# A change to a kernel

A Trainium2 kernel in Tile for eight cores. Each change is traced through the code before it is run; then its result is given, and at the end why.

## The inputs

From the reference program:

~~~python
kernel_name = 'mk_decoder_preln_d1_seqx_r4_62aa09'
~~~

The reference program's inputs, by name, type and shape, before any split over the cores:

~~~text
x: bfloat16 [16, 256, 512]
ctx_2048: bfloat16 [16, 256, 512]
L0_attn_w_down_q: bfloat16 [384, 512]
L0_attn_b_down_q: bfloat16 [384]
L0_attn_w_up_q: bfloat16 [512, 384]
L0_attn_b_up_q: bfloat16 [512]
L0_attn_w_down_kv: bfloat16 [128, 512]
L0_attn_b_down_kv: bfloat16 [128]
L0_attn_w_up_k: bfloat16 [512, 128]
L0_attn_b_up_k: bfloat16 [512]
L0_attn_w_up_v: bfloat16 [512, 128]
L0_attn_b_up_v: bfloat16 [512]
L0_attn_wq_r: bfloat16 [512, 384]
L0_attn_bq_r: bfloat16 [512]
L0_attn_wk_r: bfloat16 [512, 128]
L0_attn_bk_r: bfloat16 [512]
L0_attn_wo: bfloat16 [512, 512]
L0_attn_bo: bfloat16 [512]
L0_xattn_ssm_kernel: bfloat16 [32, 512]
L0_xattn_D: bfloat16 [32]
L0_ffn_router_w: bfloat16 [512, 16]
L0_ffn_gate_w: bfloat16 [16, 512, 192]
L0_ffn_up_w: bfloat16 [16, 512, 192]
L0_ffn_down_w: bfloat16 [16, 192, 512]
~~~

## The kernel

This version passes the check below.

~~~python
import numpy as np
from contextlib import ExitStack
import concourse.bass as bass
import concourse.tile as tile
from concourse import mybir
from concourse.libnrt import PhysicalAddress, logical_to_physical_core_id
from concourse.replica_groups import get_dma_mask_from_physical
F32 = mybir.dt.float32
F32R = mybir.dt.float32r
BF = mybir.dt.bfloat16
I32 = mybir.dt.int32
U32 = mybir.dt.uint32
AF = mybir.ActivationFunctionType
ALU = mybir.AluOpType
AX = mybir.AxisListType
P = 128
D = 512
NT = 4
NE = 16
FF = 192
CAP = 256
SL = 64
ROW = 258
BIG = 1 << 20
def input_shard_spec():
    b = ("core_a", "core_b", "hbm")
    return {"x": (b, None, None), "ctx_2048": (b, None, None)}
def _rope_tables():
    exps = np.arange(0, 4, 2, dtype=np.float64)
    tn = (1.0 / (10000.0**exps / 512.0)).astype(np.float32)
    ang = np.outer(np.arange(256, dtype=np.float32), tn).astype(np.float32).astype(np.float64)
    cos, sin = np.cos(ang), np.sin(ang)
    tab = np.zeros((64, 256), np.float32)
    for f in range(4):
        i = f // 2
        tab[f] = cos[:, i] - 1.0
        tab[32 + f] = (-sin[:, i]) if f % 2 == 0 else sin[:, i]
    return tab
def kernel(tc, ins, outs):
    import ml_dtypes
    nc = tc.nc
    out = outs[0]
    PE, V, A, G, S = nc.tensor, nc.vector, nc.scalar, nc.gpsimd, nc.sync
    eye = np.eye(P, dtype=np.float32)
    sel = np.zeros((P, P), np.float32)
    psel = np.zeros((P, P), np.float32)
    for c in range(4):
        sel[c, c] = 1.0
        sel[32 + c, c] = 1.0
        psel[c, c] = 1.0
        psel[c ^ 1, 32 + c] = 1.0
    upper = np.triu(np.ones((P, P), np.float32), 1)
    s4 = np.zeros((P, 4), np.float32)
    for j in range(4):
        for g in range(4):
            s4[32 * j + g, g] = 1.0
    iota16 = np.tile(np.arange(NE, dtype=np.float32), (P, 1))
    cst = np.concatenate([eye, psel, sel, upper, s4, iota16, iota16 * CAP], axis=1)
    NC = cst.shape[1]
    cdram = nc.inline_tensor(np.ascontiguousarray(cst.astype(ml_dtypes.bfloat16)), name="consts")
    rdram = nc.inline_tensor(_rope_tables(), name="ropetab")
    tokid = np.full((P, 9), BIG, np.int32)
    for t in range(NT):
        for k in range(2):
            tokid[:, 2 * t + k] = k * 256 + (t % 2) * P + np.arange(P)
    tdram = nc.inline_tensor(tokid, name="tokid")
    kscr = nc.dram_tensor("kscr", [32, 640], BF)
    xd = [nc.dram_tensor(f"xdisp{b}", [NE * CAP, ROW], F32) for b in range(2)]
    rd = [nc.dram_tensor(f"rret{b}", [512, D], BF) for b in range(2)]
    scat = {}
    def scatter(key, *a, **kw):
        ins_ = G.indirect_dma_start(*a, **kw)
        for o in scat.setdefault(key, []):
            tc.declare_no_dep(ins_.ins, o.ins, reason="distinct rows")
        scat[key].append(ins_)
    es = ExitStack()
    pc = es.enter_context(tc.tile_pool(name="pc", bufs=1))
    pw = es.enter_context(tc.tile_pool(name="pw", bufs=2))
    ar = es.enter_context(tc.tile_pool(name="arena", bufs=1))
    pp = es.enter_context(tc.tile_pool(name="pp", bufs=4, space=bass.MemoryType.PSUM))
    pp_es = ExitStack()
    ps2 = pp_es.enter_context(tc.tile_pool(name="ps2", bufs=2, space=bass.MemoryType.PSUM))
    def bank(dt=F32, shape=(P, 512)):
        return pp.tile(list(shape), dt, name="bank", tag="bank")
    R1, R2, R3 = 0, 65 * 1024 + 512, 112 * 1024
    cur = {}
    def at(region, shape, dt, name, off=None, bufs=1):
        n = int(np.prod(shape[1:])) * mybir.dt.size(dt)
        if off is not None:
            cur[region] = off
        o = cur.get(region, 0)
        cur[region] = o + -(-n // 32) * 32 * bufs
        return ar.tile(list(shape), dt, name=name, tag=name, offset=region + o, bufs=bufs)
    A.preload_act_table_set("natural_log_exp_and_others")
    xb = at(R1, (P, NT, D), BF, "xb")
    xv = ins["x"][:, :, :].rearrange("b (s p) d -> p (b s) d", p=P)
    S.dma_start(xb[:, 0:2, :], xv[:, 0:2, :])
    C = pc.tile([P, NC], BF, name="C")
    A.dma_start(C[:], cdram[:, :])
    S.dma_start(xb[:, 2:4, :], xv[:, 2:4, :])
    eyeB, pselB, selB, upB = C[:, 0:128], C[:, 128:256], C[:, 256:384], C[:, 384:512]
    W = {}
    def load_nat(name, rows, cols, region=R1):
        t = at(region, (P, rows // P, cols), BF, "n_" + name)
        S.dma_start(t[:], ins["L0_attn_" + name][:, :].rearrange("(r p) c -> p r c", p=P))
        W[name] = t
    load_nat("w_down_q", 384, 512)
    load_nat("w_down_kv", 128, 512)
    kn = pc.tile([32, 640], BF, name="kn")
    G.memset(kn[:], 0.0)
    S.dma_start(kn[:, 127:639], ins["L0_xattn_ssm_kernel"][:, :])
    dn = pc.tile([32, 1], BF, name="dn")
    S.dma_start(dn[:], ins["L0_xattn_D"][:].rearrange("(p o) -> p o", o=1))
    cx = at(R1, (P, NT, D), BF, "cx")
    S.dma_start(cx[:], ins["ctx_2048"][:, :, :].rearrange("b (s p) d -> p (b s) d", p=P))
    bT = pc.tile([20, P], BF, name="bT")
    r0 = 0
    for name, n in (("b_down_q", 3), ("b_down_kv", 1), ("b_up_q", 4), ("bq_r", 4), ("b_up_k", 4), ("bk_r", 4)):
        S.dma_start(bT[r0 : r0 + n, :], ins["L0_attn_" + name][:].rearrange("(r p) -> r p", p=P))
        r0 += n
    load_nat("w_up_k", 512, 128)
    load_nat("wk_r", 512, 128)
    load_nat("w_up_q", 512, 384)
    load_nat("wq_r", 512, 384)
    tab = pc.tile([64, 256], F32, name="tab")
    S.dma_start(tab[:], rdram[:, :])
    brow = pc.tile([1, 2, D], BF, name="brow")
    S.dma_start(brow[:, 0, :], ins["L0_attn_b_up_v"][:].rearrange("(o d) -> o d", o=1))
    S.dma_start(brow[:, 1, :], ins["L0_attn_bo"][:].rearrange("(o d) -> o d", o=1))
    load_nat("w_up_v", 512, 128)
    tok = pc.tile([P, 9], I32, name="tok")
    S.dma_start(tok[:], tdram[:, :])
    rwB = pc.tile([P, 4, NE], BF, name="rwB")
    S.dma_start(rwB[:], ins["L0_ffn_router_w"][:, :].rearrange("(k p) e -> p k e", p=P))
    load_nat("wo", 512, 512)
    epsT = pc.tile([P, 1], F32, name="epsT")
    V.memset(epsT[:], 1e-5)
    oneB = pc.tile([P, P], BF, name="oneB")
    V.memset(oneB[:], 1.0)
    eyeF = pc.tile([P, P], F32, name="eyeF")
    V.tensor_copy(eyeF[:], eyeB)
    io16 = pc.tile([P, 2 * NE], F32, name="io16")
    G.tensor_copy(io16[:], C[:, 516 : 516 + 2 * NE])
    ioC = io16[:, NE : 2 * NE]
    selR = pc.tile([P, P], F32R, name="selR")
    G.tensor_copy(selR[:], selB)
    seltR = at(R2, (P, 4, P), F32R, "seltR")
    for g in range(4):
        G.tensor_copy(seltR[:, g, :], C[:, 512 + g : 513 + g].to_broadcast([P, P]))
    rw = pc.tile([P, 4, NE], F32R, name="rw")
    G.tensor_copy(rw[:], rwB[:])
    def ln_stats(src):
        st = pw.tile([P, 6], F32, name="st", tag="st", bufs=4)
        V.bn_stats(st[:], src)
        mv = pw.tile([P, 2], F32, name="mv", tag="mv", bufs=4)
        V.bn_aggr(mv[:], st[:])
        rs = pw.tile([P, 2], F32, name="rs", tag="rs", bufs=4)
        A.activation(rs[:, 1:2], mv[:, 1:2], AF.Ln, bias=epsT[:, 0:1])
        A.activation(rs[:, 0:1], rs[:, 1:2], AF.Exp, scale=-0.5)
        return mv[:, 0:1], rs[:, 0:1]
    xnT = at(R1, (P, 4, 512), F32R, "xnT")
    mvs = pc.tile([P, NT, 2], F32, name="mvs")
    rss = pc.tile([P, 2, NT], F32, name="rss")
    for t0 in range(0, NT, 2):
        for t in range(t0, t0 + 2):
            st = pw.tile([P, 6], F32, name="st", tag="st", bufs=4)
            V.bn_stats(st[:], xb[:, t, :])
            V.bn_aggr(mvs[:, t, :], st[:])
        A.activation(rss[:, 1, t0 : t0 + 2], mvs[:, t0 : t0 + 2, 1], AF.Ln, bias=epsT[:, 0:1])
        A.activation(rss[:, 0, t0 : t0 + 2], rss[:, 1, t0 : t0 + 2], AF.Exp, scale=-0.5)
    for t in range(NT):
        mean, rstd = mvs[:, t, 0:1], rss[:, 0, t : t + 1]
        xn = at(R1, (P, D), F32, "xn", bufs=2) if t == 0 else ar.tile([P, D], F32, name="xn", tag="xn", bufs=2, offset=xn_off)
        if t == 0:
            xn_off = R1 + cur[R1] - 2 * 2048
        V.tensor_scalar(xn[:], xb[:, t, :], mean, rstd, op0=ALU.subtract, op1=ALU.mult)
        tp = bank()
        for k in range(4):
            PE.transpose(tp[:, 128 * k : 128 * k + 128], xn[:, 128 * k : 128 * k + 128], eyeF[:])
        A.copy(xnT[:, :, 128 * t : 128 * t + 128], tp[:].rearrange("p (k c) -> p k c", k=4))
    evi = [0]
    def evac(dst, src):
        evi[0] += 1
        if evi[0] % 2:
            V.tensor_copy(dst, src)
        else:
            A.copy(dst, src)
    def wtrans(names, cblks, rblks, dt, name, region=R1):
        T = at(region, (P, cblks, rblks * P), dt, name)
        for cb in range(cblks):
            b_ = bank()
            for r in range(rblks):
                for i, n in enumerate(names):
                    PE.matmul(
                        b_[:, P * r : P * r + P],
                        lhsT=W[n][:, r, P * cb : P * cb + P],
                        rhs=eyeB,
                        start=(i == 0),
                        stop=(i == len(names) - 1),
                    )
            evac(T[:, cb, :], b_[:, : rblks * P])
        return T
    def wrope(n, cblks, name):
        T = at(R1, (P, cblks, P), F32R, name)
        b_ = bank()
        for cb in range(cblks):
            PE.matmul(b_[:, P * cb : P * cb + P], lhsT=W[n][:, 0, P * cb : P * cb + P], rhs=pselB, start=True, stop=True)
        evac(T[:].rearrange("p a b -> p (a b)"), b_[:, : cblks * P])
        return T
    WdqT = wtrans(["w_down_q"], 4, 3, F32R, "WdqT")
    WdkvT = wtrans(["w_down_kv"], 4, 1, F32R, "WdkvT")
    bP = pc.tile([P, 24], F32, name="bP")
    b_ = bank()
    PE.matmul(b_[:, 0:20], lhsT=bT[:], rhs=C[0:20, 0:20], start=True, stop=True)
    V.tensor_copy(bP[:, 0:20], b_[:, 0:20])
    bdq, bdkv = bP[:, 0:3], bP[:, 3:4]
    bq = pc.tile([P, 4], F32, name="bq")
    V.tensor_add(bq[:], bP[:, 4:8], bP[:, 8:12])
    bk = pc.tile([P, 4], F32, name="bk")
    V.tensor_add(bk[:], bP[:, 12:16], bP[:, 16:20])
    brB = pc.tile([P, 2], BF, name="brB")
    V.tensor_copy(brB[:, 0:1], bP[:, 8:9])
    V.tensor_copy(brB[:, 1:2], bP[:, 16:17])
    b_ = bank()
    PE.matmul(b_[:, 0:2], lhsT=pselB, rhs=brB[:], start=True, stop=True)
    rb = pc.tile([P, 2], F32, name="rb")
    V.tensor_copy(rb[:], b_[:, 0:2])
    V.tensor_add(kn[:, 127:128], kn[:, 127:128], dn[:])
    S.dma_start(kscr[:, :], kn[:])
    ckT = at(R1, (P, 512), F32R, "ckT")
    b_ = bank()
    for k in range(4):
        PE.matmul(b_[:], lhsT=WdkvT[:, k, :], rhs=xnT[:, k, :], start=(k == 0), stop=(k == 3))
    A.activation(ckT[:], b_[:], AF.Identity, bias=bdkv[:, 0:1])
    cqT = at(R1, (P, 3, 512), F32R, "cqT")
    for m in range(3):
        b_ = bank()
        for k in range(4):
            PE.matmul(b_[:], lhsT=WdqT[:, k, P * m : P * m + P], rhs=xnT[:, k, :], start=(k == 0), stop=(k == 3))
        A.activation(cqT[:, m, :], b_[:], AF.Identity, bias=bdq[:, m : m + 1])
    y = at(R3, (P, 4, 32, 2, 40), BF, "y")
    cw = at(R3, (P, 4, 32, 2, 12), BF, "cw")
    for t in range(NT):
        b, hh = t // 2, t % 2
        cr = pw.tile([P, D], BF, name="cr", tag="cr")
        G.tensor_copy(cr[:], cx[:, t, ::-1])
        tb = bank(BF, (P, 4, 16, 8))
        for k in range(4):
            PE.transpose(
                tb[:, k, :, :].rearrange("p a b -> p (a b)"), cr[:, P * (3 - k) : P * (3 - k) + P], eyeB
            )
        A.copy(cw[:, :, 16 * hh : 16 * hh + 16, b, 0:8], tb[:])
        A.copy(cw[:, :, 16 * hh : 16 * hh + 16, b, 8:12], tb[:, :, :, 0:4])
    Toff = cur[R3]
    cur[R3] += 3 * 4096
    kvoff = cur[R3]
    cur[R3] += 2 * 5120
    conv_state = {}
    def conv_load(hq):
        T = ar.tile([P, 4, 512], BF, name="T", tag="T", bufs=3, offset=R3 + Toff)
        S.dma_start(T[:], bass.AP(kscr, 640 * 4 * hq, [[1, P], [640, 4], [1, 512]]))
        conv_state[("T", hq)] = T
    def conv_kv(ho):
        kv = ar.tile([P, 4, 8, 2, 5, 8], BF, name="kv", tag="kv", bufs=2, offset=R3 + kvoff)
        c8 = cw[:, :, 8 * ho : 8 * ho + 8, :, :].rearrange("p m h b i -> p m (h b) i")
        for d in range(5):
            G.tensor_mul(
                kv[:, :, :, :, d, :].rearrange("p m h b i -> p m (h b) i"), c8[:, :, :, 0:8], c8[:, :, :, d : d + 8]
            )
        conv_state[("kv", ho)] = kv
    def conv_head(h, use_act):
        T, kv = conv_state[("T", h // 4)], conv_state[("kv", h // 8)]
        b_ = bank(F32, (P, 4, 80))
        for d in range(4):
            PE.matmul(
                b_[:, d:4, :],
                lhsT=T[:, h % 4, P * d : P * d + P],
                rhs=kv[:, 0 : 4 - d, h % 8, :, :, :].rearrange("p m b d i -> p m (b d i)"),
                start=(d == 0),
                stop=(d == 3),
                skip_group_check=True,
            )
        dst = y[:, :, h, :, :].rearrange("p l b c -> p l (b c)")
        if use_act:
            A.copy(dst, b_[:])
        else:
            V.tensor_copy(dst, b_[:])
    for hq in range(3):
        conv_load(hq)
    conv_kv(0)
    conv_kv(1)
    WkT = wtrans(["w_up_k", "wk_r"], 1, 4, F32R, "WkT")
    WrkT = wrope("wk_r", 1, "WrkT")
    WqT = wtrans(["w_up_q", "wq_r"], 3, 4, F32R, "WqT")
    WrqT = wrope("wq_r", 3, "WrqT")
    WvT = wtrans(["w_up_v"], 1, 4, F32R, "WvT")
    rt = ar.tile([64, 2, 512], F32R, name="rt", tag="rt", offset=xn_off)
    def up(WT, WrT, src, nk, bias, rbc, ri, name):
        T = at(R2, (P, 4, 512), F32R, name)
        ab = bank()
        for k in range(nk):
            PE.matmul(ab[:], lhsT=WrT[:, k, :], rhs=src(k), start=(k == 0), stop=(k == nk - 1))
        for b in range(2):
            V.scalar_tensor_tensor(
                rt[:, ri, 256 * b : 256 * b + 256],
                ab[0:64, 256 * b : 256 * b + 256],
                rbc[0:64, :],
                tab[:],
                op0=ALU.add,
                op1=ALU.mult,
            )
        for g in (1, 2, 3, 0):
            b_ = bank()
            for k in range(nk):
                PE.matmul(
                    b_[:],
                    lhsT=WT[:, k, P * g : P * g + P],
                    rhs=src(k),
                    start=(k == 0),
                    stop=(k == nk - 1 and g > 0),
                )
            if g == 0:
                PE.matmul(b_[:], lhsT=selR[0:64, :], rhs=rt[:, ri, :], start=False, stop=True)
            A.activation(T[:, g, :], b_[:], AF.Identity, bias=bias[:, g : g + 1])
        return T
    kT = up(WkT, WrkT, lambda k: ckT[:], 1, bk, rb[:, 1:2], 0, "kT")
    qT = up(WqT, WrqT, lambda k: cqT[:, k, :], 3, bq, rb[:, 0:1], 1, "qT")
    vS = at(R2, (P, NT, D), BF, "vS")
    att_off = cur[R2]
    bvR = pc.tile([1, D], F32R, name="bvR")
    V.tensor_copy(bvR[:], brow[:, 0, :])
    oneR = pc.tile([1, P], F32R, name="oneR")
    V.tensor_copy(oneR[:], oneB[0:1, :])
    for t in range(NT):
        b_ = bank()
        PE.matmul(b_[:], lhsT=ckT[:, P * t : P * t + P], rhs=WvT[:, 0, :], start=True, stop=False)
        PE.matmul(b_[:], lhsT=oneR[:], rhs=bvR[:], start=False, stop=True)
        evac(vS[:, t, :], b_[:])
    cur[R2] = 38 * 1024
    woT = wtrans(["wo"], 4, 4, BF, "woT", region=R2)
    x1 = pc.tile([P, NT, D], F32, name="x1")
    for t in range(NT):
        G.tensor_copy(x1[:, t, :], xb[:, t, :])
    aT = at(R2, (P, 4, 512), BF, "aT")
    cur[R2] = att_off
    scale = 1.0 / np.sqrt(32.0)
    mx = at(R2, (P, 2, 2, P), F32, "mx")
    V.memset(mx[:], 0.0)
    nm = at(R2, (P, 512), F32R, "nm")
    pToff = R2 + cur[R2]
    cur[R2] += 3 * 4096
    def att_scores(b, g):
        for jh in range(2):
            s_ = ps2.tile([P, 2, 512], F32, name="s_", tag="s_")
            for qh in range(2):
                for jj in range(2):
                    j = 2 * jh + jj
                    PE.matmul(
                        s_[:, jj, 256 * qh : 256 * qh + 256],
                        lhsT=qT[32 * j : 32 * j + 32, g, 256 * b + P * qh : 256 * b + P * qh + P],
                        rhs=kT[32 * j : 32 * j + 32, g, 256 * b : 256 * b + 256],
                        start=True,
                        stop=True,
                    )
            V.reduce_max(
                mx[:, b, :, :].rearrange("p q (j g) -> p j q g", j=4)[:, 2 * jh : 2 * jh + 2, :, g],
                s_[:].rearrange("p j (q k) -> p j q k", q=2),
                axis=AX.X,
            )
    def att_max(b):
        b_ = bank()
        for qh in range(2):
            PE.transpose(b_[:, P * qh : P * qh + P], mx[:, b, qh, :], eyeF[:])
        A.mul(nm[:, 256 * b : 256 * b + 256], b_[:, :256], -1.0)
    def att_exp(b, g):
        pT = ar.tile([P, 4, 2, 256], BF, name="pT", tag="pT", bufs=3, offset=pToff)
        for jh in range(2):
            s_ = ps2.tile([P, 2, 512], F32, name="s_", tag="s_")
            for kb in range(2):
                for jj in range(2):
                    j = 2 * jh + jj
                    o_ = s_[:, jj, 256 * kb : 256 * kb + 256]
                    PE.matmul(
                        o_,
                        lhsT=kT[32 * j : 32 * j + 32, g, 256 * b + P * kb : 256 * b + P * kb + P],
                        rhs=qT[32 * j : 32 * j + 32, g, 256 * b : 256 * b + 256],
                        start=True,
                        stop=False,
                    )
                    PE.matmul(
                        o_,
                        lhsT=seltR[32 * j : 32 * j + 32, g, :],
                        rhs=nm[32 * j : 32 * j + 32, 256 * b : 256 * b + 256],
                        start=False,
                        stop=True,
                    )
            A.activation(
                pT[:, 2 * jh : 2 * jh + 2, :, :].rearrange("p j k q -> p j (k q)"), s_[:], AF.Exp, scale=float(scale)
            )
        return pT
    def att_pv(b, g, pT):
        o_ = bank()
        for den in range(2):
            for kb in range(2):
                for j in range(4):
                    h = 4 * g + j
                    PE.matmul(
                        o_[32 * j : 32 * j + 32, 256 * den : 256 * den + 256],
                        lhsT=oneB[:, 0:32] if den else vS[:, 2 * b + kb, 32 * h : 32 * h + 32],
                        rhs=pT[:, j, kb, :],
                        start=(kb == 0),
                        stop=(kb == 1),
                    )
        rc = pw.tile([P, 256], F32, name="rc", tag="rc")
        A.activation(rc[:], o_[:, 256:512], AF.Ln)
        A.activation(rc[:], rc[:], AF.Exp, scale=-1.0)
        V.tensor_mul(aT[:, g, 256 * b : 256 * b + 256], o_[:, 0:256], rc[:])
    qw = pc.tile([P, 4, NT, 16, 12], BF, name="qw")
    def proj(t):
        b_ = bank()
        for g in range(4):
            PE.matmul(b_[:], lhsT=aT[:, g, P * t : P * t + P], rhs=woT[:, g, :], start=(g == 0), stop=False)
        PE.matmul(b_[:], lhsT=oneB[0:1, :], rhs=brow[:, 1, :], start=False, stop=True)
        V.tensor_add(x1[:, t, :], b_[:], x1[:, t, :])
        mean, rstd = ln_stats(x1[:, t, :])
        qx = pw.tile([P, D], BF, name="qx", tag="qx")
        V.tensor_scalar(qx[:], x1[:, t, :], mean, rstd, op0=ALU.subtract, op1=ALU.mult)
        tb = bank(BF, (P, 4, 16, 8))
        for k in range(4):
            PE.transpose(tb[:, k, :, :].rearrange("p a b -> p (a b)"), qx[:, P * k : P * k + P], eyeB)
        A.copy(qw[:, :, t, :, 0:8], tb[:])
        A.copy(qw[:, :, t, :, 8:12], tb[:, :, :, 0:4])
    x2 = x1
    proff = [None]
    def prod(t):
        b, hh = t // 2, t % 2
        hs = slice(16 * hh, 16 * hh + 16)
        pr = ar.tile([P, 8, 4, 16, 8], BF, name="pr", tag="pr", bufs=2, offset=R1 + 49152)
        yy = y[:, :, hs, b, :].rearrange("p l h (d i) -> p d l h i", d=5)
        q_ = qw[:, :, t, :, :]
        for d in range(5):
            V.tensor_mul(pr[:, d, :, :, :], yy[:, d], q_[:, :, :, d : d + 8])
        for d in range(1, 4):
            V.tensor_mul(pr[:, 4 + d, :, :, d:8], yy[:, d, :, :, 0 : 8 - d], q_[:, :, :, 0 : 8 - d])
            V.tensor_mul(pr[:, 4 + d, :, :, 0:d], yy[:, d, :, :, 8 - d : 8], q_[:, :, :, 8 - d : 8])
        b_ = bank()
        for lb in range(4):
            for i in range(8):
                PE.matmul(
                    b_[:, P * lb : P * lb + P],
                    lhsT=pr[:, i, lb, :, :].rearrange("p h i -> p (h i)"),
                    rhs=eyeB,
                    start=(i == 0),
                    stop=(i == 7),
                )
        V.tensor_add(x2[:, t, :], b_[:], x1[:, t, :])
    masks = pc.tile([P, NT, NE], BF, name="masks")
    frs = {}
    def route(t):
        mean, rstd = ln_stats(x2[:, t, :])
        f = ar.tile([P, D], F32, name="f", tag="f", bufs=2, offset=R3 + Toff)
        V.tensor_scalar(f[:], x2[:, t, :], mean, rstd, op0=ALU.subtract, op1=ALU.mult)
        fr = [pc.tile([P, ROW], F32, name=f"fr{t}{k}") for k in range(2)]
        for k in range(2):
            G.tensor_copy(fr[k][:].bitcast(I32)[:, 256:257], tok[:, 2 * t + k : 2 * t + k + 1])
            G.tensor_copy(fr[k][:].bitcast(BF)[:, 0:D], f[:])
        tp = bank()
        for k in range(4):
            PE.transpose(tp[:, P * k : P * k + P], f[:, P * k : P * k + P], eyeF[:])
        fT = ar.tile([P, 4, P], F32R, name="fT", tag="fT", bufs=2, offset=R3 + Toff + 4096)
        A.copy(fT[:], tp[:].rearrange("p (k c) -> p k c", k=4))
        lg = bank(F32, (P, NE))
        for k in range(4):
            PE.matmul(lg[:], lhsT=fT[:, k, :], rhs=rw[:, k, :], start=(k == 0), stop=(k == 3))
        L = pw.tile([P, NE], F32, name="L", tag="L")
        V.tensor_copy(L[:], lg[:])
        m8 = pw.tile([P, 8], F32, name="m8", tag="m8")
        i8 = pw.tile([P, 8], U32, name="i8", tag="i8")
        V.max(m8[:], L[:])
        V.max_index(i8[:], m8[:], L[:])
        i2 = pw.tile([P, 2], F32, name="i2", tag="i2")
        V.tensor_copy(i2[:], i8[:, 0:2])
        oh = pw.tile([P, 2, NE], F32, name="oh", tag="oh")
        for k in range(2):
            V.tensor_scalar(oh[:, k, :], io16[:, 0:NE], i2[:, k : k + 1], None, op0=ALU.is_equal)
        V.tensor_add(masks[:, t, :], oh[:, 0, :], oh[:, 1, :])
        dz = pw.tile([P, 4], F32, name="dz", tag="dz")
        G.tensor_sub(dz[:, 0:1], m8[:, 1:2], m8[:, 0:1])
        A.activation(dz[:, 1:2], dz[:, 0:1], AF.Exp)
        G.tensor_scalar(dz[:, 2:3], dz[:, 1:2], 1.0, None, op0=ALU.add)
        V.reciprocal(dz[:, 3:4], dz[:, 2:3])
        G.tensor_copy(fr[0][:][:, 257:258], dz[:, 3:4])
        G.tensor_mul(fr[1][:][:, 257:258], dz[:, 1:2], dz[:, 3:4])
        po = bank(F32, (P, NE))
        t0 = t - t % 2
        if t % 2:
            PE.matmul(po[:], lhsT=oneB[:], rhs=masks[:, t0, :], start=True, stop=False)
        PE.matmul(po[:], lhsT=upB, rhs=masks[:, t, :], start=(t == t0), stop=True)
        pe = pw.tile([P, NE], F32, name="pe", tag="pe")
        V.tensor_add(pe[:], po[:], ioC)
        sl = pw.tile([P, 2], F32, name="sl", tag="sl")
        ju = pw.tile([P, 2, NE], F32, name="ju", tag="ju")
        si = pc.tile([P, 2], I32, name=f"si{t}")
        V.tensor_mul(ju[:], oh[:], pe[:].rearrange("p (o e) -> p o e", o=1).to_broadcast([P, 2, NE]))
        V.reduce_sum(sl[:], ju[:], axis=AX.X)
        V.tensor_copy(si[:], sl[:])
        frs[t] = (fr, si)
        dispatch(t, f"x{t // 2}")
    def dispatch(t, key):
        fr, si = frs[t]
        for k in range(2):
            scatter(
                key,
                out=xd[t // 2][:, :],
                out_offset=bass.IndirectOffsetOnAxis(ap=si[:, k : k + 1], axis=0),
                in_=fr[k][:],
                in_offset=None,
            )
    gu = at(R1, (P, 2, NE, 4 * FF), BF, "gu", off=0)
    def load_gu(e4):
        es_ = slice(2 * e4, 2 * e4 + 2)
        S.dma_start(gu[:, 0, es_, :], ins["L0_ffn_gate_w"][es_, :, :].rearrange("e (p k) f -> p e (k f)", k=4))
        S.dma_start(gu[:, 1, es_, :], ins["L0_ffn_up_w"][es_, :, :].rearrange("e (p k) f -> p e (k f)", k=4))
    zr = pw.tile([P, ROW], F32, name="zr", bufs=1)
    G.memset(zr[:], 0.0)
    G.tensor_copy(zr[:].bitcast(I32)[:, 256:257], tok[:, 8:9])
    xdv = [xd[b][:, :].rearrange("(e r) c -> r e c", e=NE) for b in range(2)]
    zrb = zr[0:SL, :].rearrange("p (o c) -> p o c", o=1).to_broadcast([SL, NE, ROW])
    def prefill(b, q, n=2):
        for i in range(0, NE, NE // n):
            S.dma_start(xdv[b][SL * q : SL * q + SL, i : i + NE // n, :], zrb[:, i : i + NE // n, :])
    for g in range(4):
        att_scores(0, g)
        for h in range(4 * g, 4 * g + 4):
            conv_head(h, True)
        if g < 2:
            conv_load(3 + g)
        if g == 1:
            conv_kv(2)
    prefill(0, 0)
    prefill(1, 0)
    conv_kv(3)
    att_max(0)
    conv_load(5)
    load_gu(0)
    pTs = {}
    for g in range(4):
        pTs[g] = att_exp(0, g)
        att_scores(1, g)
        if g:
            att_pv(0, g - 1, pTs[g - 1])
        for h in range(16 + 4 * g, 20 + 4 * g):
            conv_head(h, h % 2 == 0)
        if g < 2:
            conv_load(6 + g)
        load_gu(1 + g)
    att_max(1)
    att_pv(0, 3, pTs[3])
    for e4 in range(5, 8):
        load_gu(e4)
    for g in range(4):
        pTs[g] = att_exp(1, g)
        if g < 2:
            proj(g)
        if g:
            att_pv(1, g - 1, pTs[g - 1])
        if g >= 2:
            prod(g - 2)
    att_pv(1, 3, pTs[3])
    pp_es.close()
    pq = es.enter_context(tc.tile_pool(name="pq", bufs=2, space=bass.MemoryType.PSUM, reuse_waits="tile"))
    dw = at(R2, (96, NE, 2 * D), BF, "dw", off=0)
    for e4 in range(4):
        es_ = slice(4 * e4, 4 * e4 + 4)
        S.dma_start(dw[:, es_, :], ins["L0_ffn_down_w"][es_, :, :].rearrange("e (p k) f -> p e (k f)", k=2))
    pm_off = {"xg": R1 + 49152}
    eoff = [R3 + kvoff]
    def et(shape, dt, name, bufs):
        if name not in pm_off:
            n = int(np.prod(shape[1:])) * mybir.dt.size(dt)
            pm_off[name] = eoff[0]
            eoff[0] += -(-n // 32) * 32 * bufs
        return ar.tile(list(shape), dt, name=name, tag=name, bufs=bufs, offset=pm_off[name])
    class Pair:
        def __init__(self, b, i, row):
            self.b, self.i, self.row = b, i, row
        def load(self):
            self.xg = et((P, ROW), F32, "xg", NE)
            for j in range(2):
                S.dma_start(
                    self.xg[SL * j : SL * j + SL, :], xd[self.b][bass.ds(self.row + CAP * j, SL), :]
                )
        def stage1(self):
            tb = pq.tile([P, 4, P], BF, name="tb", tag="tb")
            for k in range(4):
                PE.transpose(tb[:, k, :], self.xg[:].bitcast(BF)[:, k : D : 4], eyeB)
            self.xT = et((P, 4, P), BF, "xT", 2)
            V.tensor_copy(self.xT[:], tb[:])
        def stage2(self):
            gb = bank(F32, (P, 2, FF))
            for k in range(4):
                for j in range(2):
                    PE.matmul(
                        gb[SL * j : SL * j + SL, :, :],
                        lhsT=self.xT[:, k, SL * j : SL * j + SL],
                        rhs=gu[:, :, 2 * self.i + j, FF * k : FF * k + FF],
                        start=(k == 0),
                        stop=(k == 3),
                    )
            sg = et((P, FF), F32, "sg", 2)
            A.activation(sg[:], gb[:, 0, :], AF.Silu)
            self.hh = et((P, FF), BF, "hh_", 2)
            V.tensor_mul(self.hh[:], gb[:, 1, :], sg[:])
        def stage3(self):
            hb = pq.tile([96, 2, P], BF, name="hb", tag="hb")
            for k in range(2):
                PE.transpose(hb[:, k, :], self.hh[:, k:FF:2], eyeB)
            self.hT = et((96, 2, P), BF, "hT", 2)
            V.tensor_copy(self.hT[:], hb[:])
        def stage4(self):
            ob = bank()
            for k in range(2):
                for j in range(2):
                    PE.matmul(
                        ob[SL * j : SL * j + SL, :],
                        lhsT=self.hT[:, k, SL * j : SL * j + SL],
                        rhs=dw[:, 2 * self.i + j, D * k : D * k + D],
                        start=(k == 0),
                        stop=(k == 1),
                    )
            eo = et((P, D), BF, "eo", 3)
            A.mul(eo[:], ob[:], self.xg[:][:, 257:258])
            scatter(
                f"r{self.b}",
                out=rd[self.b][:, :],
                out_offset=bass.IndirectOffsetOnAxis(ap=self.xg[:].bitcast(I32)[:, 256:257], axis=0),
                in_=eo[:],
                in_offset=None,
                bounds_check=511,
                oob_is_err=False,
            )
    NP = NE // 2
    def experts(b):
        X = [Pair(b, i, 2 * i * CAP) for i in range(NP)]
        for x in X:
            x.load()
        for i in range(-3, NP):
            if i + 3 < NP:
                X[i + 3].stage1()
            if 0 <= i + 2 < NP:
                X[i + 2].stage2()
            if 0 <= i + 1 < NP:
                X[i + 1].stage3()
            if i >= 0:
                X[i].stage4()
    route(0)
    proj(2)
    route(1)
    proj(3)
    prod(2)
    prod(3)
    route(2)
    route(3)
    po = bank(F32, (P, 2, NE))
    for tt in range(NT):
        PE.matmul(po[:, tt // 2, :], lhsT=oneB[:], rhs=masks[:, tt, :], start=(tt % 2 == 0), stop=(tt % 2 == 1))
    cmax = pc.tile([P, 1], F32, name="cmax")
    V.reduce_max(cmax[:], po[:], axis=AX.XY)
    cmi = pc.tile([P, 1], I32, name="cmi")
    V.tensor_copy(cmi[:], cmax[:])
    wz = pw.tile([P, 1], F32, name="wz", bufs=1)
    A.activation(wz[:], frs[3][0][1][:][:, 257:258], AF.Silu)
    experts(0)
    cnt = nc.values_load(cmi[0:1, 0:1], min_val=0, max_val=256)
    with tc.If(cnt > SL):
        for b in range(2):
            for q in range(1, CAP // SL):
                prefill(b, q, 1)
            for t in range(2 * b, 2 * b + 2):
                dispatch(t, f"y{b}")
        for b in range(2):
            with tc.For_i(0, CAP - SL, SL) as off:
                for i in range(NP):
                    ex = Pair(b, i, off + (2 * i * CAP + SL))
                    ex.load()
                    ex.stage1()
                    ex.stage2()
                    ex.stage3()
                    ex.stage4()
        scat.clear()
    mine = at(R3, (P, NT, D), BF, "mine", off=16 * 1024)
    every = [
        at(R3, (P, 8, D), BF, f"every{t}", off=(0, 8, 20, 28)[t] * 1024) for t in range(NT)
    ]
    r2 = at(R2, (P, 2, NT, D), BF, "r2", off=38 * 1024)
    ov = out[:, :, :].rearrange("(r b) (s p) d -> p (b s) r d", r=8, p=P)
    def combine(b):
        rv = rd[b][:, :].rearrange("(k t p) d -> p k t d", k=2, p=P)
        for t in range(2 * b, 2 * b + 2):
            S.dma_start(r2[:, :, t, :], rv[:, :, t % 2, :])
            ob = bank()
            for k in range(2):
                PE.matmul(ob[:], lhsT=eyeB, rhs=r2[:, k, t, :], start=(k == 0), stop=(k == 1))
            V.tensor_add(mine[:, t, :], ob[:], x2[:, t, :])
    with tc.collective(
        replica_groups=[list(range(8))], shared_outs=[e_[:] for e_ in every], sems=NT
    ) as cc:
        def exchange(send, recv, first=False):
            for arm in tc.SwitchCoreId([mybir.EngineType.Pool, mybir.EngineType.SP], n=128):
                r = arm.logical % 8
                root = PhysicalAddress.from_phys(
                    logical_to_physical_core_id(arm.logical - r, arm.node_id_4), node_id=arm.node_id_4
                )
                if r:
                    mask = get_dma_mask_from_physical(arm.pa.phys, root.phys)
                    for t in send:
                        cc.remote_dma(
                            every[t][:, r, :],
                            mine[:, t, :],
                            remote_sem=cc.sems[t],
                            pid=root.pnc,
                            routing_id=root.rid,
                            dma_engine_mask=mask,
                        )
                else:
                    if first:
                        cc.wait_entry_barrier(synchronizes=[e_[:] for e_ in every])
                    total = 0
                    for o in range(1, 8):
                        ph = logical_to_physical_core_id(arm.logical + o, arm.node_id_4)
                        total += bin(get_dma_mask_from_physical(ph, root.phys)).count("1")
                    for t in send:
                        S.dma_start(ov[:, t, 0, :], mine[:, t, :])
                    for t in recv:
                        cc.wait_inc(cc.sems[t], total, acquire=[every[t][:]])
                        S.dma_start(ov[:, t, 1:8, :], every[t][:, 1:8, :])
        combine(0)
        exchange((0, 1), (), first=True)
        experts(1)
        combine(1)
        exchange((2, 3), (0, 1, 2, 3))
    es.close()
~~~

## The check

Each version is built for the chip and then run in the instruction-level simulator with its race detector on. The run must end, and the outputs must be finite and agree with the reference within bounds. A version can fail by a data race, a semaphore race, a deadlock, NaN or inf, wrong values, a read of memory that it has not written, or a refusal by the build. The simulator fills memory that was never written with NaN and refuses most reads of bytes that still belong to an earlier tile. Tile gives a tile its slot at its first write; tiles of one tag take their slots in the order in which the code first writes them, while other ready work may be reordered; a deadlock over slots is found when the kernel is built. The race detector takes semaphore waits and drains, with what follows from them, as order. Queue order serves between TensorE's matmuls and transposes, except in the row-tile case below; on another engine it does not order a compute instruction's write after an earlier compute instruction's read, whatever the distance. It also counts as data races, when nothing orders them, two engines on one PSUM bank and 32-partition quadrant, reads included; two matmuls from different row tiles of one tiling mode into one bank and quadrant; and two Pool instructions in which different Q7 cores both read or both write the same 16 partitions, the cores being counted from each operand's start partition. A wait on an engine's compute instruction covers its earlier compute instructions. Most reads of SBUF or PSUM bytes last written under another tensor's name are refused, padding included.

## Change 1, to the kernel above

~~~diff
--- before.py
+++ after.py
@@ -77,12 +77,25 @@
     pc = es.enter_context(tc.tile_pool(name="pc", bufs=1))
     pw = es.enter_context(tc.tile_pool(name="pw", bufs=2))
     ar = es.enter_context(tc.tile_pool(name="arena", bufs=1))
-    pp = es.enter_context(tc.tile_pool(name="pp", bufs=4, space=bass.MemoryType.PSUM))
-    pp_es = ExitStack()
-    ps2 = pp_es.enter_context(tc.tile_pool(name="ps2", bufs=2, space=bass.MemoryType.PSUM))
+    ph = {"es": None}
+    def phase(nb, ns=0):
+        if ph["es"] is not None:
+            ph["es"].close()
+        e_ = ph["es"] = ExitStack()
+        n = ph["n"] = ph.get("n", 0) + 1
+        def pool(kind, bufs):
+            return e_.enter_context(
+                tc.tile_pool(name=f"{kind}{n}", bufs=bufs, space=bass.MemoryType.PSUM, reuse_waits="tile")
+            )
+        ph["pp"] = pool("pp", nb)
+        if ns:
+            ph["s"] = pool("ps", ns)
     def bank(dt=F32, shape=(P, 512)):
-        return pp.tile(list(shape), dt, name="bank", tag="bank")
-    R1, R2, R3 = 0, 65 * 1024 + 512, 112 * 1024
+        return ph["pp"].tile(list(shape), dt, name="bank", tag="bank")
+    def sbank():
+        return ph["s"].tile([P, 2, 512], F32, name="s_", tag="s_")
+    phase(8)
+    R1, R2, R3 = 0, 74 * 1024, 120 * 1024
     cur = {}
     def at(region, shape, dt, name, off=None, bufs=1):
         n = int(np.prod(shape[1:])) * mybir.dt.size(dt)
@@ -106,27 +119,26 @@
         W[name] = t
     load_nat("w_down_q", 384, 512)
     load_nat("w_down_kv", 128, 512)
-    kn = pc.tile([32, 640], BF, name="kn")
+    kn = at(R1, (32, 640), BF, "kn")
     G.memset(kn[:], 0.0)
     S.dma_start(kn[:, 127:639], ins["L0_xattn_ssm_kernel"][:, :])
     dn = pc.tile([32, 1], BF, name="dn")
     S.dma_start(dn[:], ins["L0_xattn_D"][:].rearrange("(p o) -> p o", o=1))
     cx = at(R1, (P, NT, D), BF, "cx")
     S.dma_start(cx[:], ins["ctx_2048"][:, :, :].rearrange("b (s p) d -> p (b s) d", p=P))
-    bT = pc.tile([20, P], BF, name="bT")
+    bT = at(R1, (24, P), BF, "bT")
     r0 = 0
-    for name, n in (("b_down_q", 3), ("b_down_kv", 1), ("b_up_q", 4), ("bq_r", 4), ("b_up_k", 4), ("bk_r", 4)):
+    for name, n in (("b_down_q", 3), ("b_down_kv", 1), ("b_up_q", 4), ("bq_r", 4), ("b_up_k", 4), ("bk_r", 4), ("b_up_v", 4)):
         S.dma_start(bT[r0 : r0 + n, :], ins["L0_attn_" + name][:].rearrange("(r p) -> r p", p=P))
         r0 += n
     load_nat("w_up_k", 512, 128)
     load_nat("wk_r", 512, 128)
     load_nat("w_up_q", 512, 384)
     load_nat("wq_r", 512, 384)
-    tab = pc.tile([64, 256], F32, name="tab")
+    tab = at(R1, (64, 256), F32, "tab")
     S.dma_start(tab[:], rdram[:, :])
-    brow = pc.tile([1, 2, D], BF, name="brow")
-    S.dma_start(brow[:, 0, :], ins["L0_attn_b_up_v"][:].rearrange("(o d) -> o d", o=1))
-    S.dma_start(brow[:, 1, :], ins["L0_attn_bo"][:].rearrange("(o d) -> o d", o=1))
+    brow = at(R1, (1, D), BF, "brow")
+    S.dma_start(brow[:], ins["L0_attn_bo"][:].rearrange("(o d) -> o d", o=1))
     load_nat("w_up_v", 512, 128)
     tok = pc.tile([P, 9], I32, name="tok")
     S.dma_start(tok[:], tdram[:, :])
@@ -142,7 +154,7 @@
     io16 = pc.tile([P, 2 * NE], F32, name="io16")
     G.tensor_copy(io16[:], C[:, 516 : 516 + 2 * NE])
     ioC = io16[:, NE : 2 * NE]
-    selR = pc.tile([P, P], F32R, name="selR")
+    selR = at(R1, (P, P), F32R, "selR")
     G.tensor_copy(selR[:], selB)
     seltR = at(R2, (P, 4, P), F32R, "seltR")
     for g in range(4):
@@ -211,8 +223,8 @@
     WdkvT = wtrans(["w_down_kv"], 4, 1, F32R, "WdkvT")
     bP = pc.tile([P, 24], F32, name="bP")
     b_ = bank()
-    PE.matmul(b_[:, 0:20], lhsT=bT[:], rhs=C[0:20, 0:20], start=True, stop=True)
-    V.tensor_copy(bP[:, 0:20], b_[:, 0:20])
+    PE.matmul(b_[:, 0:24], lhsT=bT[:], rhs=C[0:24, 0:24], start=True, stop=True)
+    V.tensor_copy(bP[:], b_[:, 0:24])
     bdq, bdkv = bP[:, 0:3], bP[:, 3:4]
     bq = pc.tile([P, 4], F32, name="bq")
     V.tensor_add(bq[:], bP[:, 4:8], bP[:, 8:12])
@@ -240,9 +252,11 @@
         A.activation(cqT[:, m, :], b_[:], AF.Identity, bias=bdq[:, m : m + 1])
     y = at(R3, (P, 4, 32, 2, 40), BF, "y")
     cw = at(R3, (P, 4, 32, 2, 12), BF, "cw")
+    cr_off = cur[R1]
+    cur[R1] += 2048
     for t in range(NT):
         b, hh = t // 2, t % 2
-        cr = pw.tile([P, D], BF, name="cr", tag="cr")
+        cr = ar.tile([P, D], BF, name="cr", tag="cr", bufs=2, offset=R1 + cr_off)
         G.tensor_copy(cr[:], cx[:, t, ::-1])
         tb = bank(BF, (P, 4, 16, 8))
         for k in range(4):
@@ -254,14 +268,14 @@
     Toff = cur[R3]
     cur[R3] += 3 * 4096
     kvoff = cur[R3]
-    cur[R3] += 2 * 5120
+    cur[R3] += 3 * 5120
     conv_state = {}
     def conv_load(hq):
         T = ar.tile([P, 4, 512], BF, name="T", tag="T", bufs=3, offset=R3 + Toff)
         S.dma_start(T[:], bass.AP(kscr, 640 * 4 * hq, [[1, P], [640, 4], [1, 512]]))
         conv_state[("T", hq)] = T
     def conv_kv(ho):
-        kv = ar.tile([P, 4, 8, 2, 5, 8], BF, name="kv", tag="kv", bufs=2, offset=R3 + kvoff)
+        kv = ar.tile([P, 4, 8, 2, 5, 8], BF, name="kv", tag="kv", bufs=3, offset=R3 + kvoff)
         c8 = cw[:, :, 8 * ho : 8 * ho + 8, :, :].rearrange("p m h b i -> p m (h b) i")
         for d in range(5):
             G.tensor_mul(
@@ -327,17 +341,21 @@
     qT = up(WqT, WrqT, lambda k: cqT[:, k, :], 3, bq, rb[:, 0:1], 1, "qT")
     vS = at(R2, (P, NT, D), BF, "vS")
     att_off = cur[R2]
-    bvR = pc.tile([1, D], F32R, name="bvR")
-    V.tensor_copy(bvR[:], brow[:, 0, :])
-    oneR = pc.tile([1, P], F32R, name="oneR")
-    V.tensor_copy(oneR[:], oneB[0:1, :])
     for t in range(NT):
         b_ = bank()
-        PE.matmul(b_[:], lhsT=ckT[:, P * t : P * t + P], rhs=WvT[:, 0, :], start=True, stop=False)
-        PE.matmul(b_[:], lhsT=oneR[:], rhs=bvR[:], start=False, stop=True)
+        PE.matmul(b_[:], lhsT=ckT[:, P * t : P * t + P], rhs=WvT[:, 0, :], start=True, stop=True)
         evac(vS[:, t, :], b_[:])
     cur[R2] = 38 * 1024
     woT = wtrans(["wo"], 4, 4, BF, "woT", region=R2)
+    bvB = pc.tile([P, 4], BF, name="bvB")
+    V.tensor_copy(bvB[:], bP[:, 20:24])
+    b_ = bank()
+    for g in range(4):
+        PE.matmul(b_[0:1, :], lhsT=bvB[:, g : g + 1], rhs=woT[:, g, :], start=(g == 0), stop=(g == 3))
+    crow = pc.tile([1, D], F32R, name="crow")
+    V.tensor_add(crow[:], b_[0:1, :], brow[:])
+    oneR = pc.tile([1, P], F32R, name="oneR")
+    V.tensor_copy(oneR[:], oneB[0:1, :])
     x1 = pc.tile([P, NT, D], F32, name="x1")
     for t in range(NT):
         G.tensor_copy(x1[:, t, :], xb[:, t, :])
@@ -351,7 +369,7 @@
     cur[R2] += 3 * 4096
     def att_scores(b, g):
         for jh in range(2):
-            s_ = ps2.tile([P, 2, 512], F32, name="s_", tag="s_")
+            s_ = sbank()
             for qh in range(2):
                 for jj in range(2):
                     j = 2 * jh + jj
@@ -375,7 +393,7 @@
     def att_exp(b, g):
         pT = ar.tile([P, 4, 2, 256], BF, name="pT", tag="pT", bufs=3, offset=pToff)
         for jh in range(2):
-            s_ = ps2.tile([P, 2, 512], F32, name="s_", tag="s_")
+            s_ = sbank()
             for kb in range(2):
                 for jj in range(2):
                     j = 2 * jh + jj
@@ -420,7 +438,7 @@
         b_ = bank()
         for g in range(4):
             PE.matmul(b_[:], lhsT=aT[:, g, P * t : P * t + P], rhs=woT[:, g, :], start=(g == 0), stop=False)
-        PE.matmul(b_[:], lhsT=oneB[0:1, :], rhs=brow[:, 1, :], start=False, stop=True)
+        PE.matmul(b_[:], lhsT=oneR[:], rhs=crow[:], start=False, stop=True)
         V.tensor_add(x1[:, t, :], b_[:], x1[:, t, :])
         mean, rstd = ln_stats(x1[:, t, :])
         qx = pw.tile([P, D], BF, name="qx", tag="qx")
@@ -481,8 +499,12 @@
         i2 = pw.tile([P, 2], F32, name="i2", tag="i2")
         V.tensor_copy(i2[:], i8[:, 0:2])
         oh = pw.tile([P, 2, NE], F32, name="oh", tag="oh")
-        for k in range(2):
-            V.tensor_scalar(oh[:, k, :], io16[:, 0:NE], i2[:, k : k + 1], None, op0=ALU.is_equal)
+        V.tensor_tensor(
+            oh[:],
+            io16[:, 0:NE].rearrange("p (o e) -> p o e", o=1).to_broadcast([P, 2, NE]),
+            i2[:].rearrange("p (k o) -> p k o", o=1).to_broadcast([P, 2, NE]),
+            op=ALU.is_equal,
+        )
         V.tensor_add(masks[:, t, :], oh[:, 0, :], oh[:, 1, :])
         dz = pw.tile([P, 4], F32, name="dz", tag="dz")
         G.tensor_sub(dz[:, 0:1], m8[:, 1:2], m8[:, 0:1])
@@ -529,13 +551,14 @@
     def prefill(b, q, n=2):
         for i in range(0, NE, NE // n):
             S.dma_start(xdv[b][SL * q : SL * q + SL, i : i + NE // n, :], zrb[:, i : i + NE // n, :])
+    phase(4, 2)
     for g in range(4):
         att_scores(0, g)
         for h in range(4 * g, 4 * g + 4):
             conv_head(h, True)
         if g < 2:
             conv_load(3 + g)
-        if g == 1:
+        if g == 0:
             conv_kv(2)
     prefill(0, 0)
     prefill(1, 0)
@@ -544,6 +567,7 @@
     conv_load(5)
     load_gu(0)
     pTs = {}
+    phase(2, 3)
     for g in range(4):
         pTs[g] = att_exp(0, g)
         att_scores(1, g)
@@ -558,22 +582,27 @@
     att_pv(0, 3, pTs[3])
     for e4 in range(5, 8):
         load_gu(e4)
-    for g in range(4):
-        pTs[g] = att_exp(1, g)
-        if g < 2:
-            proj(g)
-        if g:
-            att_pv(1, g - 1, pTs[g - 1])
-        if g >= 2:
-            prod(g - 2)
+    phase(4, 2)
+    proj(0)
+    pTs[0] = att_exp(1, 0)
+    proj(1)
+    prod(0)
+    pTs[1] = att_exp(1, 1)
+    att_pv(1, 0, pTs[0])
+    prod(1)
+    route(0)
+    pTs[2] = att_exp(1, 2)
+    att_pv(1, 1, pTs[1])
+    route(1)
+    pTs[3] = att_exp(1, 3)
+    att_pv(1, 2, pTs[2])
     att_pv(1, 3, pTs[3])
-    pp_es.close()
-    pq = es.enter_context(tc.tile_pool(name="pq", bufs=2, space=bass.MemoryType.PSUM, reuse_waits="tile"))
+    phase(8)
     dw = at(R2, (96, NE, 2 * D), BF, "dw", off=0)
-    for e4 in range(4):
-        es_ = slice(4 * e4, 4 * e4 + 4)
+    for e2 in range(8):
+        es_ = slice(2 * e2, 2 * e2 + 2)
         S.dma_start(dw[:, es_, :], ins["L0_ffn_down_w"][es_, :, :].rearrange("e (p k) f -> p e (k f)", k=2))
-    pm_off = {"xg": R1 + 49152}
+    pm_off = {"xg0": R1 + 65536, "xg1": R1 + 49152}
     eoff = [R3 + kvoff]
     def et(shape, dt, name, bufs):
         if name not in pm_off:
@@ -581,86 +610,95 @@
             pm_off[name] = eoff[0]
             eoff[0] += -(-n // 32) * 32 * bufs
         return ar.tile(list(shape), dt, name=name, tag=name, bufs=bufs, offset=pm_off[name])
-    class Pair:
+    class Quad:
         def __init__(self, b, i, row):
             self.b, self.i, self.row = b, i, row
-        def load(self):
-            self.xg = et((P, ROW), F32, "xg", NE)
-            for j in range(2):
-                S.dma_start(
-                    self.xg[SL * j : SL * j + SL, :], xd[self.b][bass.ds(self.row + CAP * j, SL), :]
-                )
+        def load(self, tag):
+            self.xg = []
+            for h in range(2):
+                xg = et((P, ROW), F32, tag, NE // 2)
+                for j in range(2):
+                    S.dma_start(
+                        xg[SL * j : SL * j + SL, :], xd[self.b][bass.ds(self.row + CAP * (2 * h + j), SL), :]
+                    )
+                self.xg.append(xg)
         def stage1(self):
-            tb = pq.tile([P, 4, P], BF, name="tb", tag="tb")
-            for k in range(4):
-                PE.transpose(tb[:, k, :], self.xg[:].bitcast(BF)[:, k : D : 4], eyeB)
-            self.xT = et((P, 4, P), BF, "xT", 2)
+            tb = bank(BF, (P, 2, 4, P))
+            for h in range(2):
+                for k in range(4):
+                    PE.transpose(tb[:, h, k, :], self.xg[h][:].bitcast(BF)[:, k : D : 4], eyeB)
+            self.xT = et((P, 2, 4, P), BF, "xT", 2)
             V.tensor_copy(self.xT[:], tb[:])
         def stage2(self):
-            gb = bank(F32, (P, 2, FF))
-            for k in range(4):
-                for j in range(2):
-                    PE.matmul(
-                        gb[SL * j : SL * j + SL, :, :],
-                        lhsT=self.xT[:, k, SL * j : SL * j + SL],
-                        rhs=gu[:, :, 2 * self.i + j, FF * k : FF * k + FF],
-                        start=(k == 0),
-                        stop=(k == 3),
-                    )
-            sg = et((P, FF), F32, "sg", 2)
-            A.activation(sg[:], gb[:, 0, :], AF.Silu)
-            self.hh = et((P, FF), BF, "hh_", 2)
-            V.tensor_mul(self.hh[:], gb[:, 1, :], sg[:])
+            self.hh = et((P, 2, FF), BF, "hh_", 2)
+            gbs = [bank(F32, (P, 2, FF)) for h in range(2)]
+            for h in range(2):
+                for k in range(4):
+                    for j in range(2):
+                        PE.matmul(
+                            gbs[h][SL * j : SL * j + SL, :, :],
+                            lhsT=self.xT[:, h, k, SL * j : SL * j + SL],
+                            rhs=gu[:, :, 4 * self.i + 2 * h + j, FF * k : FF * k + FF],
+                            start=(k == 0),
+                            stop=(k == 3),
+                        )
+            for h in range(2):
+                sg = et((P, FF), F32, "sg", 2)
+                A.activation(sg[:], gbs[h][:, 0, :], AF.Silu)
+                V.tensor_mul(self.hh[:, h, :], gbs[h][:, 1, :], sg[:])
         def stage3(self):
-            hb = pq.tile([96, 2, P], BF, name="hb", tag="hb")
-            for k in range(2):
-                PE.transpose(hb[:, k, :], self.hh[:, k:FF:2], eyeB)
-            self.hT = et((96, 2, P), BF, "hT", 2)
+            hb = bank(BF, (96, 2, 2, P))
+            for h in range(2):
+                for k in range(2):
+                    PE.transpose(hb[:, h, k, :], self.hh[:, h, k:FF:2], eyeB)
+            self.hT = et((96, 2, 2, P), BF, "hT", 2)
             V.tensor_copy(self.hT[:], hb[:])
         def stage4(self):
-            ob = bank()
-            for k in range(2):
-                for j in range(2):
-                    PE.matmul(
-                        ob[SL * j : SL * j + SL, :],
-                        lhsT=self.hT[:, k, SL * j : SL * j + SL],
-                        rhs=dw[:, 2 * self.i + j, D * k : D * k + D],
-                        start=(k == 0),
-                        stop=(k == 1),
-                    )
-            eo = et((P, D), BF, "eo", 3)
-            A.mul(eo[:], ob[:], self.xg[:][:, 257:258])
-            scatter(
-                f"r{self.b}",
-                out=rd[self.b][:, :],
-                out_offset=bass.IndirectOffsetOnAxis(ap=self.xg[:].bitcast(I32)[:, 256:257], axis=0),
-                in_=eo[:],
-                in_offset=None,
-                bounds_check=511,
-                oob_is_err=False,
-            )
-    NP = NE // 2
-    def experts(b):
-        X = [Pair(b, i, 2 * i * CAP) for i in range(NP)]
-        for x in X:
-            x.load()
-        for i in range(-3, NP):
-            if i + 3 < NP:
-                X[i + 3].stage1()
-            if 0 <= i + 2 < NP:
-                X[i + 2].stage2()
-            if 0 <= i + 1 < NP:
-                X[i + 1].stage3()
+            obs = [bank() for h in range(2)]
+            for h in range(2):
+                for k in range(2):
+                    for j in range(2):
+                        PE.matmul(
+                            obs[h][SL * j : SL * j + SL, :],
+                            lhsT=self.hT[:, h, k, SL * j : SL * j + SL],
+                            rhs=dw[:, 4 * self.i + 2 * h + j, D * k : D * k + D],
+                            start=(k == 0),
+                            stop=(k == 1),
+                        )
+            for h in range(2):
+                eo = et((P, D), BF, "eo", 3)
+                A.mul(eo[:], obs[h][:], self.xg[h][:][:, 257:258])
+                scatter(
+                    f"r{self.b}",
+                    out=rd[self.b][:, :],
+                    out_offset=bass.IndirectOffsetOnAxis(ap=self.xg[h][:].bitcast(I32)[:, 256:257], axis=0),
+                    in_=eo[:],
+                    in_offset=None,
+                    bounds_check=511,
+                    oob_is_err=False,
+                )
+    NQ = NE // 4
+    X = [[Quad(b, i, 4 * i * CAP) for i in range(NQ)] for b in range(2)]
+    def experts(b, lo, hi):
+        for i in range(lo, hi):
+            if i + 3 < NQ:
+                X[b][i + 3].stage1()
+            if 0 <= i + 2 < NQ:
+                X[b][i + 2].stage2()
+            if 0 <= i + 1 < NQ:
+                X[b][i + 1].stage3()
             if i >= 0:
-                X[i].stage4()
-    route(0)
+                X[b][i].stage4()
+    for x_ in X[0]:
+        x_.load("xg0")
     proj(2)
-    route(1)
     proj(3)
     prod(2)
     prod(3)
     route(2)
     route(3)
+    for x_ in X[1]:
+        x_.load("xg1")
     po = bank(F32, (P, 2, NE))
     for tt in range(NT):
         PE.matmul(po[:, tt // 2, :], lhsT=oneB[:], rhs=masks[:, tt, :], start=(tt % 2 == 0), stop=(tt % 2 == 1))
@@ -670,7 +708,7 @@
     V.tensor_copy(cmi[:], cmax[:])
     wz = pw.tile([P, 1], F32, name="wz", bufs=1)
     A.activation(wz[:], frs[3][0][1][:][:, 257:258], AF.Silu)
-    experts(0)
+    experts(0, -3, NQ)
     cnt = nc.values_load(cmi[0:1, 0:1], min_val=0, max_val=256)
     with tc.If(cnt > SL):
         for b in range(2):
@@ -680,9 +718,9 @@
                 dispatch(t, f"y{b}")
         for b in range(2):
             with tc.For_i(0, CAP - SL, SL) as off:
-                for i in range(NP):
-                    ex = Pair(b, i, off + (2 * i * CAP + SL))
-                    ex.load()
+                for i in range(NQ):
+                    ex = Quad(b, i, off + (4 * i * CAP + SL))
+                    ex.load("xg0")
                     ex.stage1()
                     ex.stage2()
                     ex.stage3()
@@ -734,9 +772,11 @@
                     for t in recv:
                         cc.wait_inc(cc.sems[t], total, acquire=[every[t][:]])
                         S.dma_start(ov[:, t, 1:8, :], every[t][:, 1:8, :])
+        experts(1, -3, 0)
         combine(0)
-        exchange((0, 1), (), first=True)
-        experts(1)
+        exchange((0, 1), (0, 1), first=True)
+        experts(1, 0, NQ)
         combine(1)
-        exchange((2, 3), (0, 1, 2, 3))
+        exchange((2, 3), (2, 3))
+    ph["es"].close()
     es.close()
~~~

### Trace

1. The diff in order.
 - PSUM pools become phases: `phase(8)`, `phase(4, 2)`, `phase(2, 3)`, `phase(4, 2)`, `phase(8)`. R2 moves to 74 KiB and R3 to 120 KiB.
 - `kn`, `bT` (now 24 rows), `tab`, `brow` (now one row), `selR` and `cr` move into the arena.
 - `bP` gains 4 filled columns. `kv` gets 3 slots, and `conv_kv(2)` moves to g == 0.
 - The V bias leaves `vS` and enters `crow` through `bvB` and `woT`.
 - `oh` is built by one `tensor_tensor`.
 - The second attention phase is interleaved with `proj`, `prod` and `route`.
 - `dw` loads in 8 pieces. `Pair` becomes `Quad`, with tags `xg0` and `xg1`.
 - `experts` takes a range, and the first exchange also receives tiles 0 and 1.

2. PSUM capacity. Phases use 8, 4+2·2, 2+3·2, 4+2·2 and 8 banks, always 8. The widest new tile is `bank(BF, (P, 2, 4, P))`: 1024·2 = 2048 bytes, one bank. `hb` is 1024 bytes and `gb` 1536. No tile object is used after its phase closes: `att_pv(0, 3, ...)` precedes the second `phase(4, 2)`, and `att_pv(1, 3, ...)` precedes the last `phase(8)`.

3. R1 layout. xb 4096, w_down_q 7168, w_down_kv 8192, kn 9472, cx 13568, bT 13824, w_up_k 14848, wk_r 15872, w_up_q 18944, wq_r 22016, tab 23040, brow 24064, w_up_v 25088, wo 29184, selR 29696, xnT 37888, xn 41984, WdqT 48128, WdkvT 50176, ckT 52224, cqT 58368, cr 60416, WkT 62464, WrkT 62976, WqT 69120, WrqT 70656, WvT 72704. R2 starts at 75776, so it fits.

4. R2 and R3. seltR, kT, qT and vS reach 22528; mx and nm reach 26624; three pT slots reach 38912 = 38·1024. woT and aT end at 47104, exactly 122880 − 75776. R3: y 20480, cw 26624, T 38912, kv 54272, so the arena ends at 177152. Expert tiles from `kvoff` take 4096 + 1536 + 1536 + 2048 + 3072 = 12288, below the 15360 of kv.

5. Is SBUF full? With 32-byte rounding, `pc` comes to 28512: x1 8192, `fr` 8448, qw 6144, crow 2048, C 1120, eyeF and oneR 512 each, and 1536 in small tiles. `pw` comes to 6656: qx and rc 2048 each, zr 1056, the rest 1504. The total is 177152 + 28512 + 6656 = 212320. The Trainium skill's SBUF page puts about 208 KiB, 212992, above the descriptor scratch. That leaves a few hundred bytes: tight, but inside.

6. Overlays in R1. `gu` covers 0–49152; its first write `load_gu(0)` is written after every reader of `brow`, `tab`, `selR`, `kn` and `xb`. `pr` covers 49152–65536. `xg0` covers 65536 + 8·1056 = 73984, over WqT, WrqT and WvT, all consumed by then. `xg1` lies over `pr`, and its loads are written after `prod(3)`. No tile waits on a reader written later.

7. V bias. bP[p, 20+g] is b_up_v[128g+p]. aT's partition p of block g is channel 128g+p, since h = 4g+j sits at 32j, and woT[:, g, :] contracts over the same p. Softmax rows sum to one, so adding bv·woT after the projection is equal. `V.tensor_add(crow[:], b_[0:1, :], brow[:])` has one PSUM and one SBUF input, which is legal. `b_[0:1, :]` is written by four accumulating matmuls before being read. In `proj` a float32r K=1 matmul ends a bf16 group; the output is fp32, and each matmul's two operands agree in kind.

8. `tensor_tensor` for `oh`: io16 broadcasts over k and i2 over e, giving oh[p, k, e] = (e == i2[k]), shape [P, 2, 16]. Both inputs start at partition 0, so no quadrant mismatch arises.

9. Convolution slots. kv(2) takes the third slot at g = 0. kv(3) needs kv(0)'s slot, whose heads 0–7 are written in g = 0 and 1. T loads 3, 4, 5, 6 and 7 follow T0, T1, T2, T3 and T4, whose heads are all written before each load. This order closes without a cycle.

10. Attention interleave. `proj(0)` follows all four `att_pv(0, ...)`. pT with 3 slots: exp0, exp1, pv0, exp2, pv1, exp3 (slot of pT0, freed by pv0), pv2, pv3. `route(0)` writes `f` over T after all heads are done. Its dispatch goes to xd[0], already filled by `prefill(0, 0)`. `xg0` loads come after dispatches 0 and 1, and `xg1` loads after 2 and 3.

11. Could two engines meet on a bank in `Quad`? ScalarE reads gbs[h][:, 0] and VectorE gbs[h][:, 1] of one bank, but the multiply takes `sg`, so it waits for the activation. tb, hb and ob each have one reading engine. The two j halves of `gb` use separate quadrant pairs, so `start` in one does not clear the other's bits. The s_ tiles keep one row tile per bank, and each reuse follows a reader.

12. Pipeline. `experts(1, -3, 0)` runs stage1 on 0, 1 and 2, stage2 on 0 and 1, stage3 on 0. The third xT needs slot 0, freed by stage2[0], and that stage is written after stage1[2]'s predecessor in i = -2, hence earlier. i = 0 then runs stage1[3] (slot of X1, consumed), stage2[2], stage3[1], stage4[0]. Two hh_ and hT slots suffice. In a middle trip, i = 1 runs stage2[3], stage3[2] and stage4[1]; i = 3 runs stage4[3] only.

13. Overflow branch. Rows off + 4i·256 + 64 + 256(2h+j) cover experts 4i to 4i+3. It reuses `xg0`, not the live `xg1`, which already holds rows 0–63 of batch 1. The dispatch rewrites the same rows.

14. Exchange. Root now waits on sems 0 and 1 within the first switch. Senders send tiles 0 and 1 in their first switch and never wait on root's later work, so no cycle forms. Each semaphore is waited on once with its own total. `every` (R3 up to 36864) does not meet the expert tiles at 38912, so `experts(1)` may run beside arriving writes; y, T and f are finished by `route(3)`. The internals of the collective are not printed.

15. Weighing. No fault was followed to an end. The riskiest items are the SBUF margin of a few hundred bytes and the new `xg1` over `pr`. The latter closes with `x_.load("xg1")` standing after `prod(3)` and `route(3)`. The forecast is that the version passes.

Verdict before the run: it passes the check (chance of passing: 77 in 100).

### Result

The version passed the check.

## Why change 1 passed

A near version deadlocked:

~~~text
concourse.bass_interp.DeadlockException: Deadlock detected!
Tile pr_1564 (needed by I-1565, InstTensorTensor from kernel.py::458) is waiting for a slot of tag 'pr' (without tag= or offset=, a tile's tag is its name) of pool 'arena' (bufs=2); live tiles on the bytes of that tag's free slots: xg_1494, xg_1497, xg_1500, xg_1503, xg_1506, xg_1509, xg_1512, xg_1515.
If tiles on the same bytes must be live at the same time, give one of them other bytes, for example with offset= or a larger ring window.
Core 0, ins I-1577, InstMatmult from kernel.py::465 deadlocked waiting for instruction I-1565, InstTensorTensor from kernel.py::458 to complete in instruction I-1577
[cut]
~~~

From that version to this one (the hunks that bear on the fault; 6 others are left out):

~~~diff
--- before.py
+++ after.py
@@ -96,5 +96,5 @@
         return ph["s"].tile([P, 2, 512], F32, name="s_", tag="s_")
     phase(8)
-    R1, R2, R3 = 0, 65 * 1024 + 512, 112 * 1024
+    R1, R2, R3 = 0, 74 * 1024, 120 * 1024
     cur = {}
     def at(region, shape, dt, name, off=None, bufs=1):
@@ -601,5 +603,5 @@
         es_ = slice(2 * e2, 2 * e2 + 2)
         S.dma_start(dw[:, es_, :], ins["L0_ffn_down_w"][es_, :, :].rearrange("e (p k) f -> p e (k f)", k=2))
-    pm_off = {"xg": R1 + 49152}
+    pm_off = {"xg0": R1 + 65536, "xg1": R1 + 49152}
     eoff = [R3 + kvoff]
     def et(shape, dt, name, bufs):
@@ -612,8 +614,8 @@
         def __init__(self, b, i, row):
             self.b, self.i, self.row = b, i, row
-        def load(self):
+        def load(self, tag):
             self.xg = []
             for h in range(2):
-                xg = et((P, ROW), F32, "xg", NE)
+                xg = et((P, ROW), F32, tag, NE // 2)
                 for j in range(2):
                     S.dma_start(
@@ -689,5 +691,5 @@
                 X[b][i].stage4()
     for x_ in X[0]:
-        x_.load()
+        x_.load("xg0")
     proj(2)
     proj(3)
@@ -697,5 +699,5 @@
     route(3)
     for x_ in X[1]:
-        x_.load()
+        x_.load("xg1")
     po = bank(F32, (P, 2, NE))
     for tt in range(NT):
~~~

The place most easily broken is `X[0]`'s early load: `x_.load("xg0")` stands before `prod(2)` and `prod(3)`, while the tiles are last read by `experts(0, -3, NQ)`, written after both.

`pr` holds two slots of 8192 bytes, R1 + 49152 to 65536. In the near version `pm_off = {"xg": R1 + 49152}` put `X[0]`'s eight 1056-byte tiles on 49152 to 57600. That covers all of `pr` slot 0 and 256 bytes of slot 1. The message lists exactly eight live `xg` tiles, and `pr_1564` (likely `prod(2)`'s) waiting for them. Matmul I-1577 waits for I-1565, which needs that slot. The transposes that must come before the `xg` tiles are released first write `bank` tiles that the code first writes after that matmul's `bank` tile, and tiles of one tag are first written in code order, so nothing can move. The rule, from the message: tiles on the same bytes must not need to be live at once.

Now `"xg0": R1 + 65536` starts where `pr` ends and ends at 73984, below R2 at 75776. The old R2 of 67072 left no such room. `"xg1": R1 + 49152` still lies over `pr`, but `x_.load("xg1")` follows `prod(3)`. In the passing kernel before the change, `experts(0)` did its own loads after both `prod` calls, which protected it.

On a chip. No chip run of this version is shown, and a pass in the simulator leaves that open.

The trace in hindsight. The forecast was right. Step 6 decided it, giving `pr` as 49152–65536 and `xg0` as 65536 to 73984, with `xg1` loaded after `prod(3)`; step 15 names the same closing line. The trace did not spell out that `xg0` is live across `prod(2)` and `prod(3)`, which is why it needs bytes of its own. The recounted sums stand: 72704 for R1, 47104 for R2, 54272 for R3, and 28512 + 6656 + 177152 = 212320, a few hundred bytes inside about 208 KiB. The pass settles the space doubt of step 5 and the slot orders of steps 9, 10 and 12 for the build. Step 14 rested on collective internals that are not printed.

To carry over. When loads are moved ahead of other work, list every arena tile sharing their bytes that is first written between the load and the loaded tile's last read. An overlap there can leave the later tile waiting for a slot that only work queued behind it can free.
